# A change to a kernel

A Trainium2 kernel in raw Bass. Each change is traced through the code before it is run; then its result is given, and at the end why.

## The inputs

The reference program's inputs, by name, type and shape:

~~~text
x: float32 [1, 2048, 256]
ctx_768: float32 [1, 1601, 192]
mask_BxS2_bf1: bool [1, 1601]
L0_xattn_g_norm: float32 [256]
L0_xattn_null_kv: float32 [2, 64]
L0_xattn_Wq: float32 [256, 1024]
L0_xattn_Wkv: float32 [192, 2048]
L0_xattn_Wout: float32 [1024, 256]
L0_xattn_g_out: float32 [256]
L0_ffn_k0: bool [512, 1024]
L0_ffn_k1: bool [1024, 1024]
L0_ffn_k2: bool [1024, 256]
L0_ffn_s0: float32 []
L0_ffn_s1: float32 []
L0_ffn_s2: float32 []
~~~

## The kernel

This version passes the check below. Parts that the changes do not touch are left out, as marked.

~~~python
from contextlib import ExitStack
from itertools import islice
import concourse.bass as bass
from concourse import mybir
F32 = mybir.dt.float32
F32R = mybir.dt.float32r
U8 = mybir.dt.uint8
ALU = mybir.AluOpType
ACT = mybir.ActivationFunctionType
AX = mybir.AxisListType
P = 128
SEQ, DIM = 2048, 256
CTX, CDIM = 1601, 192
HEADS, HD = 16, 64
INNER = HEADS * HD
PAIRS = HEADS // 2
QT = SEQ // P
QB, QW = 4, 512
DC = DIM // P
KEYS = CTX + 1
KT = (KEYS + P - 1) // P
KPAD = KT * P
NULL_TILE, NULL_ROW = CTX // P, CTX % P
CAUG = CDIM + 2
C1 = CAUG - P
KCH = KPAD // 4
# ... lines 27 to 31 left out
SW = QW // 2
FF = 1024
# ... lines 34 to 45 left out
CT_N = (KT + 1) // 2
# ... lines 47 to 49 left out
V_CUT = 6 * P
PARTS = {0: [("T1", 0), ("T3", 0)], 1: [("W", 0)], 2: [("W", 1)], 3: [("T1", 1), ("T3", 1)]}
K_AT, Q_AT, MX_AT, L_AT, C_AT = (4, 5, 6, 10), (11, 14, 18, 19), (21, 3, 8, 16), (9, 15, 22, 2), (17, 18)
# ... lines 53 to 60 left out
    at = MXJ - 1 if plain else REST_AT[qb]
# ... lines 62 to 91 left out
        for job in jobs:
# ... lines 93 to 95 left out
        if last and c in C_AT:
# ... lines 97 to 102 left out
PLAN_LAST, X_LAST, Y_LAST, _ = plan_pair(False, True)
# ... lines 104 to 113 left out
        for job in (("XT", 2 * c), ("XT", 2 * c + 1), ("Q", c)):
# ... lines 115 to 118 left out
    for job in ahead:
# ... lines 120 to 124 left out
    for job in order:
        if job[0] in ("CT", "XT", "V", "P"):
# ... lines 127 to 155 left out
    return next(y for at in plan for y, job in at["spare"] if job == ("L", dn, qb))
def seeds_until(step):
    k, odd = divmod(step, 2)
    if k < ALL_BY_VECTOR:
        return k + 1, 2 * k + 1 + odd
    return ALL_BY_VECTOR + 2 * (k - ALL_BY_VECTOR) + 1 + odd, 2 * ALL_BY_VECTOR
# ... lines 162 to 172 left out
CHAIN_N = len(ORDER)
def rows(g):
    return slice(HD * g, HD * g + HD)
# ... lines 176 to 181 stand in the diff
    m_dram = nc.dram_tensor("m_scratch", [PAIRS, QB, 2, QW], F32, kind="Internal").ap()
    r_dram = nc.dram_tensor("r_scratch", [PAIRS, QB, 2, QW], F32, kind="Internal").ap()
    with ExitStack() as es:
        def psum(name, shape):
            return es.enter_context(nc.psum_tensor(name, shape, F32))
        def sem(name):
            return es.enter_context(nc.semaphore(name))
        start = (nc.sbuf_base + 63) // 64 * 64
        at = {"": start}
        def sb(name, shape, dt=F32, region=""):
            size = 1
            for n in shape[1:]:
                size *= n
            size = (size * (1 if dt == U8 else 4) + 63) // 64 * 64
            t = nc.alloc_sbuf_tensor_at(name, shape, dt, offset=at[region])
            at[region] += size
            return t
        ident = sb("ident", [P, P])
        ones = sb("ones", [P, HD])
# ... lines 201 to 205 left out
        keybias = sb("keybias", [P, KT])
        gcol = sb("gcol", [P, DC])
# ... lines 208 to 210 left out
        mx = sb("mx", [P, 2, HD])
        rowbuf = [sb(f"rowbuf{r}", [8, P]) for r in range(2)]
        at["shift"] = at[""]
        shift = [sb(f"shift{r}", [P, 2, QW]) for r in range(2)]
# ... lines 215 to 223 stand in the diff
            ql.append(sb(f"ql{u}", [P, SEQ], F32R))
            kh.append(sb(f"kh{u}", [P, KPAD], F32R))
            kl.append(sb(f"kl{u}", [P, KPAD], F32R))
# ... lines 227 to 243 stand in the diff
        wv0 = sb("wv0", [P, INNER], region="head")
        wv1 = sb("wv1", [P, INNER], region="head")
        vsb = [sb(f"vsb{r}", [P, INNER], region="head") for r in range(2)]
        ctxA = sb("ctxA", [P, KT, CAUG], region="head")
        assert at["head"] <= end_early
        xs = sb("xs", [P, QT, DIM], region="head")
        mask8 = sb("mask8", [KT, P], U8, region="head")
        maskf = sb("maskf", [KT, P], region="head")
        grow = sb("grow", [DC, P], region="head")
        m13 = sb("m13", [P, KT], region="head")
        st = sb("st", [P, QT, 6], region="head")
# ... lines 255 to 260 stand in the diff
        k2raw = sb("k2raw", [P, FK, DIM], U8, region="spent")
        gout = sb("gout", [P, DIM], region="spent")
        wo_sb = sb("wo_sb", [P, PAIRS, DIM], region="spent")
        at["sum"] = at["spent"]
        hf = [sb(f"hf{r}", [P, QW], region="spent") for r in range(2)]
        assert at["spent"] <= end_tail0, (at["spent"], end_tail0)
        xres = sb("xres", [P, QT, DIM], region="tail0")
        w0 = sb("w0", [P, DC, FF], F32R, region="tail0")
        w1 = [sb("w1_0", [P, FF], F32R, region="tail0")]
# ... lines 270 to 273 left out
        assert at["tail0"] <= end_spent, (at["tail0"], end_spent)
        at["late"] = end_all
        attn = [sb(f"attn{r}", [P, DIM], region="spent") for r in range(2)]
        assert at["spent"] <= end_tail0, (at["spent"], end_tail0)
        at["odd"] = end_all + (FK - 2) * FF * 4
        w1 += [sb(f"w1_{k}", [P, FF], F32R, region="late") for k in range(1, FK)]
        otb = sb("otb", [P, PAIRS, QW], region="late")
        acc_d = sb("acc_d", [P, 2, QW], region="sum")
# ... lines 282 to 292 stand in the diff
        ylo = sb("ylo", [P, DC, QW], F32R, region="tail1")
        h0hi = sb("h0hi", [P, FK, QW], F32R, region="tail1")
        assert at["tail1"] <= end_early
        h0lo = sb("h0lo", [P, FK, QW], F32R, region="tail1")
        assert at["tail1"] <= end_early + 3 * 2 * QW * 4
# ... lines 298 to 300 left out
        assert at["tail1"] <= end_all, (at["tail1"], end_all)
# ... lines 302 to 314 left out
        ps_tr = ps_c = [ps_s[0][:, g, :] for g in range(2)]
# ... lines 316 to 319 left out
        ld_ctx = [sem(f"ld_ctx{c}") for c in range(3)]
        ld_mask, ld_x, ld_g = sem("ld_mask"), [sem(f"ld_x{c}") for c in range(4)], sem("ld_g")
        ld_wv, ld_null_k = sem("ld_wv"), sem("ld_null_k")
# ... lines 323 to 328 stand in the diff
        null_set = sem("null_set")
        maskf_made, maskT_made, m13_made, keybias_made = sem("maskf_made"), sem("maskT_made"), sem("m13_made"), sem("keybias_made")
        flag_made = sem("flag_made")
        ctx_masked = sem("ctx_masked")
        tr_made, tr_free = sem("tr_made"), sem("tr_free")
# ... lines 334 to 338 left out
        w_loaded = [sem(f"w_loaded{u}") for u in range(2)]
# ... lines 340 to 386 left out
        def y_bank(c, j, pair):
            return ps_o[j % 2] if pair is None else ps_o[spare_bank(c)[0]]
        def slot(u, s):
            return (STEPS * u + s) % RING
        FIRST_PAIR, LAST_PAIR = (0, 0, 0), (PAIRS - 1, (PAIRS - 1) // 2, (PAIRS - 1) % 2)
        def after(pair):
            if pair is None:
# ... lines 394 to 396 left out
        def pair_loop(eng, body):
            body(FIRST_PAIR, PLAN_FIRST, True, False)
            for n in range(1, PAIRS - 1):
                body((n, n // 2, n % 2), PLAN, False, False)
            body(LAST_PAIR, PLAN_LAST, False, True)
        def turns_before(b):
            return 0 if isinstance(b, int) and b == 0 else 8 * b - 4
# ... lines 404 to 413 stand in the diff
            for h in range(2):
                tiles = slice(h * half, (h + 1) * half)
                sp.dma_start(ctxA[:, tiles, 0:CDIM], ctx_in[0, h * half * P:(h + 1) * half * P, :].rearrange("(t p) c -> p t c", p=P)).then_inc(ld_ctx[h], 16)
            sp.wait_ge(clear_ctx, 2)
            sp.dma_start(mask8[0:NULL_TILE, :], mask[0, 0:NULL_TILE * P].rearrange("(t p) -> t p", p=P)).then_inc(ld_mask, 16)
            sp.dma_start(mask8[NULL_TILE:KT, 0:NULL_ROW], mask[:, NULL_TILE * P:CTX]).then_inc(ld_mask, 16)
            sp.dma_start(ctxA[0:NULL_ROW, NULL_TILE, 0:CDIM], ctx_in[0, NULL_TILE * P:CTX, :]).then_inc(ld_ctx[2], 16)
            sp.dma_start(grow[:, :], g_norm.rearrange("(c p) -> c p", p=P)).then_inc(ld_gn, 16)
            def load_x(c):
                sp.dma_start(xs[:, 4 * c:4 * c + 4, :], x[0, c * QW:(c + 1) * QW, :].rearrange("(t p) d -> p t d", p=P)).then_inc(ld_x[c], 16)
# ... lines 424 to 446 stand in the diff
            def store_shift(n, qb):
                b = blocks(n, qb)
                sp.wait_ge(row_made, b + 1)
                sp.dma_start(m_dram[n, qb].rearrange("g (t w) -> (g t) w", w=P), rowbuf[qb % 2][:, :]).then_inc(shift_stored, 16)
            def spread_shift(n, qb):
# ... lines 452 to 457 left out
                sp.dma_start(shift[qb % 2][:, :, :], m_dram[n, qb].unsqueeze(0).broadcast_to([P, 2, QW])).then_inc(shift_set[qb], 16)
# ... lines 459 to 461 left out
            def store_sums(n, qb):
                b = blocks(n, qb)
                sp.wait_ge(s_copied, b + 1)
                for g in range(2):
                    sp.dma_start(s_dram[n, qb, g].rearrange("(h w) -> h w", w=SW), s_sb[g * HD:g * HD + HD:32, :]).then_inc(s_stored, 16)
# ... lines 467 to 474 left out
            def spread_rec(n, qb):
                b = blocks(n, qb)
                sp.wait_ge(r_stored, 16 * (b + 1))
                for g in range(2):
                    sp.dma_start(rb[rows(g), :], r_dram[n, qb, g, :].unsqueeze(0).broadcast_to([HD, QW])).then_inc(r_loaded, 16)
            def store_o(n, qb):
                sp.wait_ge(norm_done, blocks(n, qb) + 1)
                sp.dma_start(o_dram[n, :, qb * QW:(qb + 1) * QW], o_sb[qb % 2][:, :]).then_inc(o_stored[qb % 2], 16)
# ... lines 483 to 488 stand in the diff
                    store_v(job[1] // 2)
                    stores += 1
                    if stores == 1:
                        spread_shift(0, 0)
                elif job[0] == "MX":
# ... lines 494 to 496 left out
            sp.dma_start(vp[0][NULL_ROW:NULL_ROW + 1, NULL_TILE, :].rearrange("a (h d) -> a h d", h=2),
                         null_kv[1:2, :].unsqueeze(1).broadcast_to([1, 2, HD])).then_inc(v_loaded[0], 16)
            for r in range(2):
# ... lines 500 to 505 stand in the diff
                n, half, u = pair
                nn, nhalf, nu = after(pair)
                if not last:
                    sp.wait_ge(q_lo, QB * (n + 1))
                    sp.wait_ge(k_lo, 4 * (n + 1))
                    load_pair_weights(sp, nn, nu)
# ... lines 512 to 514 left out
                if not last:
                    sp.dma_start(vp[nu][:, :, :], v_dram[nn]).then_inc(v_loaded[nu], 16)
# ... lines 517 to 530 left out
                if last:
                    sp.wait_ge(o_stored[0], 16 * (2 * PAIRS - 1))
# ... lines 533 to 539 left out
                if last:
                    sp.wait_ge(y0_var, 2)
                    sp.wait_ge(o_stored[1], 16 * (2 * PAIRS - 1))
# ... lines 543 to 562 left out
            for r in range(2):
                sp.wait_ge(o_stored[r], 16 * 2 * PAIRS)
# ... lines 565 to 573 left out
        def _(gp):
            gp.memset(ctxA[:, NULL_TILE, :], 0.0).then_inc(clear_ctx, 1)
            gp.memset(mask8[:, :], 0).then_inc(clear_ctx, 1)
            gp.memset(ident[:, :], 0.0).then_inc(ident_made, 1)
            gp.wait_ge(ident_made, 1)
            gp.affine_select(out=ident[:, :], in_=ident[:, :], compare_op=ALU.not_equal, fill=1.0, base=0,
                             pattern=[[-1, P]], channel_multiplier=1).then_inc(ident_made, 1)
            gp.memset(ones[:, :], 1.0).then_inc(init, 1)
            gp.wait_ge(init, 1)
# ... lines 583 to 598 stand in the diff
            def add(n, u, qb, k):
                b = blocks(n, qb)
                chain, tiles = adds_of(b)[k]
                sum_to = acc_odd[:, :, :] if chain else acc[qb % 2][:, :, :]
                terms = [prob[:, slot(u, KT * qb + kt), :, :] for kt in tiles]
# ... lines 604 to 612 left out
                gp.tensor_tensor(sum_to, terms[0], terms[1], ALU.add).then_inc(sums_p, 1)
            def normalise_o(n, qb):
# ... lines 615 to 617 left out
                gp.tensor_tensor(o_sb[qb % 2][:, :], o_sb[qb % 2][:, :], rb[:, :], ALU.mult).then_inc(norm_done, 1)
            def root_of_block_0(r):
                gp.wait_ge(y0_var, 2 + r)
                gp.tensor_scalar(y0var[r][:, :], y0mv[r][:, :, 1], EPS, None, ALU.add).then_inc(y0_root, 1)
                gp.tensor_scalar(y0nm[r][:, :], y0mv[r][:, :, 0], -1.0, None, ALU.mult).then_inc(y0_root, 1)
# ... lines 623 to 625 left out
                gp.tensor_tensor(y0nm[r][:, :], y0nm[r][:, :], y0rs[r][:, :], ALU.mult).then_inc(y0_root, 1)
            def body(pair, plan, first, last):
                n, half, u = pair
                for qb in range(QB):
                    adds = adds_of(blocks(n, qb))
                    for k in range(len(adds)):
# ... lines 632 to 635 left out
                        add(n, u, qb, k)
                        if qb == 0 and k == 0 and not first:
                            normalise_o(n - 1, 2)
                    if qb == 0 and not first:
                        normalise_o(n - 1, 3)
# ... lines 641 to 649 stand in the diff
            def root(i, r, n):
                gp.wait_ge(cv_made, n + 1)
                gp.tensor_tensor(cve[i % 2][:, r:r + 1], cmv[i % 2][:, r, 1:2], epscol[:, :], ALU.add).then_inc(cve_made, 1)
# ... lines 653 to 663 left out
        def _(act):
            act.sem_inc(p_made, S_BUFS)
            act.sem_inc(f_free, 3)
            def spare(c, j, job, pair):
                at = y_count(j, pair)
                ps = y_bank(c, j, pair)
                if job[0] in "KQ":
                    nxt, _, nu = after(pair)
                    act.wait_ge(y_job_made, at + 1)
                    if job[0] == "K":
                        cols = slice(job[2] * KCH, (job[2] + 1) * KCH)
                        act.activation(kh[nu][:, cols], ps[:, 0:KCH], ACT.Copy).then_inc(k_hi, 1)
                    else:
                        cols = slice(job[2] * QW, (job[2] + 1) * QW)
                        act.activation(qh[nu][:, cols], ps[:, :], ACT.Copy).then_inc(q_hi, 1)
                elif job[0] == "MX":
# ... lines 680 to 685 left out
                    act.activation(rowbuf[qb % 2][:, :], ps[0:8, 0:P], ACT.Copy, scale=-1.0).then_inc(row_made, 1)
                    act.wait_ge(row_made, b + 1)
                    act.sem_inc(y_job_free, 1)
                else:
# ... lines 690 to 694 left out
                    act.activation(s_sb[:, :], ps[:, 0:SW], ACT.Copy).then_inc(s_copied, 1)
                    act.wait_ge(s_copied, b + 1)
                    act.sem_inc(y_job_free, 1)
            def copy_o(n, qb, first):
# ... lines 699 to 702 left out
                act.activation(o_sb[qb % 2][:, :], ps_o[qb % 2][:, :], ACT.Copy).then_inc(o_copied, 1)
            def evac_v(h):
                kt, half = h // 2, h % 2
                act.wait_ge(vh_made, h + 1)
                if half == 0 and kt >= 2:
                    act.wait_ge(v_stored[kt % 2], 16 * (kt // 2))
                    act.wait_ge(vp0_filled, kt - 1)
                act.activation(vsb[kt % 2][:, half * 512:(half + 1) * 512], ps_v[h % 2],
                               ACT.Copy).then_inc(vh_free, 1)
# ... lines 712 to 717 left out
            def high_part(what, r):
                cols = slice(V_CUT, KPAD) if r else slice(0, V_CUT)
                if what == "W":
                    act.wait_ge(ld_wv, 48)
                    act.activation(whi[r][:, :], (wv1 if r else wv0)[:, :], ACT.Copy).then_inc(v_hi, 1)
                elif what == "T1":
                    act.wait_ge(tr_free, CT_N)
                    act.activation(chi0[:, cols], cT0[:, cols], ACT.Copy).then_inc(v_hi, 1)
                else:
                    act.activation(c1[rows(0), cols], cT1[rows(0), cols], ACT.Copy).then_inc(v_hi, 1)
            act.wait_ge(init, 5)
            act.activation(preload[:, 0:1], epscol[:, :], ACT.Sqrt)
            for n, job in HEAD:
                if job[0] == "CT":
                    i = job[1]
                    tiles = min(2, KT - 2 * i)
                    cols = slice(2 * i * P, (2 * i + tiles) * P)
                    act.wait_ge(tr_made, i + 1)
                    act.activation(cT0[:, cols], ps_tr[i % 2][:, 0:tiles * P], ACT.Copy)
                    act.activation(cT1[:, cols], ps_tr[i % 2][0:C1, 2 * P:(2 + tiles) * P], ACT.Copy).then_inc(tr_free, 1)
                    if i >= CT_N - 2:
                        root()
                elif job[0] == "P":
                    high_part(*job[1:])
                elif job[0] == "XT":
                    t = 2 * job[1]
# ... lines 744 to 757 stand in the diff
                        act.wait_ge(gcol_made, 1)
            def load_ffn_weights(i):
                if i == 0:
                    act.wait_ge(k_lo, 4 * PAIRS)
                    act.wait_ge(q_lo, QB * PAIRS)
                    act.dma_start(k1raw[:, :, :], k1.rearrange("(c p) n -> p c n", p=P)).then_inc(ld_raw, 16)
                elif i == 1:
                    act.dma_start(k0raw[:, :, :], k0.rearrange("(c p) n -> p c n", p=P)).then_inc(ld_raw, 16)
                elif i == 2:
                    act.dma_start(k2raw[:, :, :], k2.rearrange("(c p) n -> p c n", p=P)).then_inc(ld_raw, 16)
                elif i == 3:
                    act.dma_start(wo_sb[:, :, :], wout.rearrange("(c p) n -> p c n", p=P)).then_inc(ld_wo, 16)
                else:
                    act.dma_start(gout[:, :], g_out.unsqueeze(0).broadcast_to([P, DIM])).then_inc(ld_gout, 16)
            def last_sums():
                act.wait_ge(y_job_made, y_count(Y_LAST, LAST_PAIR) + 1)
                act.wait_ge(s_stored, 32 * (QB * PAIRS - 1))
                act.activation(s_sb[:, :], ps_last[:, 0:SW], ACT.Copy).then_inc(s_copied, 1)
            def scale_block_0(r, tiles):
                act.wait_ge(y0_root, 4 * (r + 1))
                for t in tiles:
                    act.activation(y0[:, t, :], (xres if r else y0)[:, t, :], ACT.Identity, bias=y0nm[r][:, t:t + 1],
                                   scale=y0rs[r][:, t:t + 1]).then_inc(y0_scaled, 1)
            def seed(n, c):
                if CYCLES * n + c >= ALL_BY_VECTOR:
                    return
                for s in (2 * c, 2 * c + 1):
                    qb, kt = s // KT, s % KT
# ... lines 786 to 794 left out
                    act.activation(ps_s[s % S_BUFS][:, heads, :], shift[qb % 2][:, heads, :], ACT.Copy).then_inc(seeded_a, 1)
            def body(pair, plan, first, last):
# ... lines 797 to 799 left out
                for c in range(CYCLES):
                    for s in (2 * c, 2 * c + 1):
                        kt = s % KT
# ... lines 803 to 851 left out
            def round_y(b, t):
                act.wait_ge(t_made, turns_before(b) + t + 1)
                act.activation(yhi[:, :, t * P:(t + 1) * P], ps_t[t % 2][:, 0:DIM].rearrange("p (c q) -> p c q", c=DC),
                               ACT.Copy).then_inc(yhi_made, 1)
# ... lines 856 to 858 left out
            def relu(b, j, scale):
# ... lines 860 to 863 left out
                act.activation(hf[j % 2][:, :], ps_f[j % 3], ACT.Relu, scale=scale).then_inc(h_made, 1)
                act.wait_ge(h_made, 16 * b + j + 1)
                act.sem_inc(f_free, 1)
            def tail(b, with_next):
# ... lines 868 to 870 left out
                if start:
                    act.wait_ge(sums_p, sums_until(QB * PAIRS))
                for m in range(8):
                    if start and m in (3, 4):
                        half = slice(4 * (m - 3), 4 * (m - 2))
                        act.activation(w2[:, half, :], k2raw[:, half, :], ACT.Identity, bias=minus_one[:, :], scale=2.0).then_inc(w2_made, 1)
# ... lines 877 to 879 left out
                for m in range(DC):
                    j = 16 + m
                    act.wait_ge(f_made, 18 * b + j + 1)
                    act.activation(fT[m][:, :], ps_f[j % 3], ACT.Copy, scale=s2x8[:, :]).then_inc(fT_made, 1)
                    act.wait_ge(fT_made, DC * b + m + 1)
# ... lines 885 to 892 left out
        def _(dve):
# ... lines 894 to 898 left out
            dve.wait_ge(ld_mask, 32)
            dve.tensor_copy(maskf[:, :], mask8[:, :]).then_inc(maskf_made, 1)
            dve.wait_ge(maskT_made, 1)
# ... lines 902 to 909 stand in the diff
            dve.tensor_copy(gcol[:, :], ps_o[1][:, 0:DC]).then_inc(gcol_made, 1)
            for i in range(CT_N):
                if 2 * i == NULL_TILE:
                    dve.wait_ge(ld_ctx[2], 16)
                elif 2 * i % (NULL_TILE // 2) == 0:
                    dve.wait_ge(ld_ctx[4 * i // NULL_TILE], 16)
                for kt in range(2 * i, min(2 * i + 2, KT)):
                    masked = dve.tensor_scalar(ctxA[:, kt, 0:CDIM], ctxA[:, kt, 0:CDIM], m13[:, kt:kt + 1], None, ALU.mult)
# ... lines 918 to 926 left out
            def normalise(c):
# ... lines 928 to 931 left out
                for t in range(4 * c, 4 * c + 4):
                    dve.tensor_scalar(xs[:, t, :], xs[:, t, :], mv[:, t, 0:1], rs[:, t:t + 1],
                                      ALU.subtract, ALU.mult).then_inc(ln_out, 1)
            def rest_of_keys(c, j, pair):
                nxt, _, nu = after(pair)
                cols = slice(c * KCH, (c + 1) * KCH)
                ps = y_bank(K_AT[c], j, pair)
                dve.wait_ge(k_hi, 4 * nxt + c + 1)
                dve.tensor_tensor(kl[nu][:, cols], ps[:, 0:KCH], kh[nu][:, cols].bitcast(F32), ALU.subtract).then_inc(k_lo, 1)
                dve.wait_ge(k_lo, 4 * nxt + c + 1)
                dve.sem_inc(y_job_free, 1)
            def rest_of_queries(c, j, pair):
                nxt, _, nu = after(pair)
                cols = slice(c * QW, (c + 1) * QW)
                ps = y_bank(Q_AT[c], j, pair)
                dve.wait_ge(q_hi, QB * nxt + c + 1)
                dve.tensor_tensor(ql[nu][:, cols], ps[:, :], qh[nu][:, cols].bitcast(F32), ALU.subtract).then_inc(q_lo, 1)
                dve.wait_ge(q_lo, QB * nxt + c + 1)
                dve.sem_inc(y_job_free, 1)
            def maxima(j, job, pair, ps, halves=None):
                dn, qb, i, k = job
                at = x_count(j, pair)
                if k == 0 and pair is not None or qb:
                    dve.wait_ge(mx_made, blocks(0 if pair is None else pair[0] + dn, qb))
                dve.wait_ge(x_made, at + 1)
                if halves is not None:
                    g, h = halves
                    dve.reduce_max(mxh[:, g, i // MXF, i % MXF:i % MXF + 1], ps[:, g, 0:MXW], AX.X).then_inc(x_half_free, 1)
                    dve.reduce_max(mxh[:, h, i // MXF, i % MXF:i % MXF + 1], ps[:, h, 0:MXW], AX.X).then_inc(x_free, 1)
                elif i < MXJ - 1:
                    dve.reduce_max(mxh[:, :, i // MXF, i % MXF], ps[:, :, 0:MXW], AX.X).then_inc(x_free, 1)
                else:
                    dve.reduce_max(mxh[:, :, :, MXF], ps[:, :, 0:4 * MXR].rearrange("p g (t k) -> p g t k", k=MXR), AX.X).then_inc(x_free, 1)
                if k == MXJ - 1:
                    dve.wait_ge(x_free, at + 1)
                    if pair is None:
                        dve.wait_ge(init, 6)
# ... lines 969 to 975 left out
            def normalise_late(qb):
# ... lines 977 to 980 left out
                dve.tensor_tensor(o_sb[qb % 2][:, :], o_sb[qb % 2][:, :], rb[:, :], ALU.mult).then_inc(norm_done, 1)
# ... lines 982 to 988 left out
            def statistics_of_block_0(i, j):
                at = x_count(j, LAST_PAIR)
                dve.wait_ge(x_made, at + 1)
                dve.wait_ge(pv_done, RING + STEPS * (PAIRS - 1))
# ... lines 993 to 997 left out
                for t in range(2 * i, 2 * i + 2):
                    got = dve.bn_aggr(y0mv[0][:, t, :], y0st[:, t, :])
# ... lines 1000 to 1005 stand in the diff
                cols = slice(V_CUT, KPAD) if r else slice(0, V_CUT)
                if what == "W":
                    dve.tensor_tensor(wlo[r][:, :], (wv1 if r else wv0)[:, :], whi[r][:, :].bitcast(F32), ALU.subtract).then_inc(v_lo, 1)
                elif what == "T1":
                    dve.tensor_tensor(clo0[:, cols], cT0[:, cols], chi0[:, cols].bitcast(F32), ALU.subtract).then_inc(v_lo, 1)
                else:
                    dve.tensor_tensor(c1[rows(1), cols], cT1[rows(0), cols], c1[rows(0), cols].bitcast(F32), ALU.subtract).then_inc(v_lo, 1)
# ... lines 1013 to 1015 left out
            for j, job in HEAD:
                if job[0] == "K":
                    rest_of_keys(job[1], j, None)
                    if job[1] == 3:
                        statistics(2)
                        statistics(3)
                        for c in range(1, 4):
# ... lines 1023 to 1028 stand in the diff
                    maxima(j, job[1:], None, head_x(j))
            def attn_block_0(part):
                if part == 0:
# ... lines 1032 to 1034 left out
                    dve.tensor_tensor(y0[:, :, :], y0[:, :, :], gout[:, :].unsqueeze(1).broadcast_to([P, 4, DIM]), ALU.mult).then_inc(y0_step, 1)
                    return
                half = slice(2 * part - 2, 2 * part)
                dve.wait_ge(y0_step, 5)
                dve.tensor_tensor(xres[:, half, :], xres[:, half, :], y0[:, half, :], ALU.add).then_inc(y0_step, 1)
# ... lines 1040 to 1047 left out
            def split_small_weights(q):
                if q == 0:
                    dve.wait_ge(ld_raw, 48)
                    dve.wait_ge(ld_g, 48)
                    dve.wait_ge(pv_done, RING + STEPS * (PAIRS - 1))
                    dve.tensor_scalar(s2x8[:, :], scol[:, 2:3], 8.0, None, ALU.mult).then_inc(s2_made, 1)
                cols = slice(q * DIM, (q + 1) * DIM)
                dve.tensor_tensor(w0[:, :, cols], k0raw[:, 0:DC, cols], k0raw[:, DC:2 * DC, cols], ALU.subtract).then_inc(w0_made, 1)
            def seed(n, c):
                alone = CYCLES * n + c >= ALL_BY_VECTOR
                for s in (2 * c, 2 * c + 1) if alone else (2 * c,):
                    qb, kt = s // KT, s % KT
# ... lines 1060 to 1187 left out
        def _(pe):
# ... lines 1189 to 1194 left out
            def project_v(h, part):
                kt, half = h // 2, h % 2
                keys, cols = slice(kt * P, (kt + 1) * P), slice(half * 512, (half + 1) * 512)
# ... lines 1198 to 1207 left out
                else:
                    pe.matmul(ps_v[h % 2], c1[:, keys], whi[1][:, cols], start=False, stop=False)
                    pe.matmul(ps_v[h % 2], c1[:, keys], wlo[1][:, cols], start=False, stop=True).then_inc(vh_made, 1)
# ... lines 1211 to 1238 left out
            def spare(c, j, job, pair, plan=None):
                at = y_count(j, pair)
                ps = y_bank(c, j, pair)
                if pair is None:
# ... lines 1243 to 1245 left out
                    elif job[0] == "MX":
                        pe.wait_ge(y_job_free, at)
                    elif at >= 2:
                        pe.wait_ge(y_job_free, at - 1)
                else:
                    pe.wait_ge(y_job_free, at)
                    if plan[c]["third"] is not None:
# ... lines 1253 to 1256 left out
                if job[0] == "K":
                    nxt, nhalf, nu = after(pair)
                    i = job[2]
# ... lines 1260 to 1280 stand in the diff
                    n = 0 if pair is None else pair[0] + dn
                    pe.wait_ge(mx_made, blocks(n, qb) + 1)
                    if pair is None:
                        pe.wait_ge(init, 6)
                    pe.matmul(ps[0:HD, 0:P], mx[:, qb % 2, :], ident[:, :], start=True, stop=True).then_inc(y_job_made, 1)
                else:
                    _, dn, qb = job
                    sums(ps, pair[0] + dn, qb)
            def sums(ps, n, qb):
                b = blocks(n, qb)
                terms = [prob[:, slot(n % 2, KT * qb + kt), :, :] for kt in BY_TENSOR.get(b, ())] + [acc[qb % 2]]
                for i, term in enumerate(terms):
                    if i == len(terms) - 1:
                        pe.wait_ge(sums_p, sums_until(b + 1))
                    for q in range(4):
                        cols = slice(q % 2 * SW, (q % 2 + 1) * SW)
                        last = pe.matmul(ps[quarter(q), 0:SW], ones[:, 0:32], term[:, q // 2, cols], start=(i == 0), stop=(i == len(terms) - 1))
                last.then_inc(y_job_made, 1)
            for n, job in HEAD:
                if job[0] == "CT":
# ... lines 1301 to 1304 left out
                    if i >= 2:
                        pe.wait_ge(tr_free, i - 1)
# ... lines 1307 to 1310 left out
                    if i == CT_N - 1:
                        pe.wait_ge(tr_free, CT_N)
                elif job[0] == "XT":
# ... lines 1314 to 1317 left out
                    pe.wait_ge(tr_free, i - 1)
# ... lines 1319 to 1327 left out
                elif job[0] == "SA":
                    if n == HEAD_BESIDE_Q + 1:
                        pe.wait_ge(tr_free, CT_N + XT_N)
# ... lines 1331 to 1337 left out
            def scores(n, u, s):
                qb, kt = s // KT, s % KT
# ... lines 1340 to 1348 left out
            def values(n, u, s, plan, pair):
                qb, kt = s // KT, s % KT
# ... lines 1351 to 1359 left out
            def last_sums(u):
# ... lines 1361 to 1364 left out
                for i, term in enumerate(terms):
                    for q in range(4):
                        cols = slice(q % 2 * SW, (q % 2 + 1) * SW)
# ... lines 1368 to 1505 left out
~~~

## The check

Each version is built for the chip and then run in the instruction-level simulator with its race detector on. The run must end, and the outputs must be finite and agree with the reference within bounds. A version can fail by a data race, a semaphore race, a deadlock, NaN or inf, wrong values, a read of memory that it has not written, or a refusal by the build. The simulator fills memory that was never written with NaN and refuses most reads of bytes that still belong to an earlier tile.

## Change 1, to the kernel above

~~~diff
--- before.py
+++ after.py
@@ -176,6 +176,8 @@
 def quarter(q):
     return slice(32 * q, 32 * q + 32)
 def xattn_ffn_kernel(nc, x, ctx_in, mask, g_norm, null_kv, wq, wkv, wout, g_out, k0, k1, k2, s0, s1, s2, out):
+    wh_dram = nc.dram_tensor("wh_scratch", [PAIRS, P, 4, P], F32R, kind="Internal").ap()
+    wl_dram = nc.dram_tensor("wl_scratch", [PAIRS, P, 4, P], F32R, kind="Internal").ap()
     v_dram = nc.dram_tensor("v_scratch", [PAIRS, P, KT, P], F32, kind="Internal").ap()
     o_dram = nc.dram_tensor("o_scratch", [PAIRS, P, SEQ], F32, kind="Internal").ap()
     s_dram = nc.dram_tensor("s_scratch", [PAIRS, QB, 2, QW], F32, kind="Internal").ap()
@@ -215,9 +217,11 @@
         s8, r8 = sb("s8", [P, 8]), sb("r8", [P, 8])
         s_sb, rb = sb("s_sb", [P, SW]), sb("rb", [P, QW])
         o_sb = [sb(f"o_sb{r}", [P, QW]) for r in range(2)]
-        wqp = sb("wqp", [P, DC, P])
-        wkp0 = [sb(f"wkp0_{u}", [P, P]) for u in range(2)]
-        wkp1 = [sb(f"wkp1_{u}", [C1, P]) for u in range(2)]
+        wkp0 = sb("wkp0", [P, P])
+        wkp1 = sb("wkp1", [C1, P])
+        whp = sb("whp", [P, 4, P], F32R)
+        wlp = sb("wlp", [P, 3, P], F32R)
+        wln = sb("wln", [C1, P], F32R)
         qh, ql, kh, kl = [], [], [], []
         def operands(u):
             qh.append(sb(f"qh{u}", [P, SEQ], F32R))
@@ -227,17 +231,21 @@
         at["tail0"] = at[""]
         operands(0)
         at["spent"] = at["raw"] = end_spent = at[""]
-        xT = sb("xT", [P, DC, SEQ])
+        xlo = sb("xlo", [P, DC, SEQ], F32R)
         cT0 = sb("cT0", [P, KPAD])
+        at["c1n"] = at[""]
         cT1 = sb("cT1", [C1, KPAD])
+        c1n = sb("c1n", [C1, KPAD], F32R, region="c1n")
         end_tail0 = at["tail1"] = at["head"] = at[""]
         operands(1)
         end_early = at[""]
         prob = sb("prob", [P, RING, 2, QW])
         end_head = at[""]
+        at["wlo0"] = at[""]
         vp1 = sb("vp1", [P, KT, P])
         at["vp0"] = at[""]
         vp = [sb("vp0", [P, KT, P]), vp1]
+        at["whi"] = at[""]
         acc = [sb(f"acc{r}", [P, 2, QW]) for r in range(2)]
         end_all = at[""]
         assert end_all <= nc.sbuf_usable_end, end_all
@@ -255,6 +263,11 @@
         mv = sb("mv", [P, QT, 2], region="head")
         sd = sb("sd", [P, QT], region="head")
         rs = sb("rs", [P, QT], region="head")
+        null_ind = sb("null_ind", [P, KT], region="head")
+        nk, nkl = sb("nk", [1, P], region="head"), sb("nkl", [1, P], F32R, region="head")
+        at["wrest"] = at["head"]
+        wraw = sb("wraw", [P, 4, INNER], region="head")
+        wrest = sb("wrest", [P, 4, INNER], F32R, region="wrest")
         assert at["head"] <= end_head
         k0raw = sb("k0raw", [P, 2 * DC, FF], U8, region="spent")
         k1raw = sb("k1raw", [P, FK, FF], U8, region="spent")
@@ -282,11 +295,15 @@
         fT = [sb(f"fT{m}", [P, QW], region="shift") for m in range(DC)]
         at["parts"] = end_all
         chi0, clo0, c1 = [sb(name, [P, KPAD], F32R, region="parts") for name in ("chi0", "clo0", "c1")]
+        wst = [sb(f"wst{r}", [P, 4, P], F32R, region="parts") for r in range(2)]
+        nkh = sb("nkh", [1, P], F32R, region="parts")
         assert at["parts"] <= at["odd"]
-        at["parts"] = at["odd"] + FF * 4
-        whi = [sb(f"whi{r}", [P, INNER], F32R, region="parts") for r in range(2)]
-        wlo = [sb(f"wlo{r}", [P, INNER], F32R, region="parts") for r in range(2)]
-        assert at["parts"] <= at["late"]
+        at["xhi"] = at["odd"] + FF * 4
+        xhi = sb("xhi", [P, DC, SEQ], F32R, region="xhi")
+        assert at["xhi"] <= at["late"]
+        at["wlo1"] = at["odd"]
+        whi = [sb(f"whi{r}", [P, INNER], F32R, region="whi") for r in range(2)]
+        wlo = [sb(f"wlo{r}", [P, INNER], F32R, region=f"wlo{r}") for r in range(2)]
         acc_odd = sb("acc_odd", [P, 2, QW], region="odd")
         assert at["late"] <= nc.sbuf_usable_end, (at["late"], nc.sbuf_usable_end)
         yhi = sb("yhi", [P, DC, QW], F32R, region="tail1")
@@ -323,6 +340,8 @@
         init = sem("init")
         v_hi, v_lo, v_null, v_rest = sem("v_hi"), sem("v_lo"), sem("v_null"), sem("v_rest")
         vp0_filled = sem("vp0_filled")
+        ld_wraw, w_split, w_stored, x_hi, c1n_made = sem("ld_wraw"), sem("w_split"), sem("w_stored"), sem("x_hi"), sem("c1n_made")
+        ld_nk, nk_split, ld_nulls = sem("ld_nk"), sem("nk_split"), sem("ld_nulls")
         ld_gn, gT_made, gcol_made = sem("ld_gn"), sem("gT_made"), sem("gcol_made")
         ident_made = sem("ident_made")
         clear_ctx = sem("clear_ctx")
@@ -404,10 +423,9 @@
         def blocks(n, qb):
             return QB * n + qb
         def load_pair_weights(eng, n, u):
-            c = n * P
-            eng.dma_start(wqp[:, :, :], wq[:, bass.ds(c, P)].rearrange("(c p) n -> p c n", p=P)).then_inc(w_loaded[u], 16)
-            eng.dma_start(wkp0[u][:, :], wkv[0:P, bass.ds(c, P)]).then_inc(w_loaded[u], 16)
-            eng.dma_start(wkp1[u][0:CDIM - P, :], wkv[P:CDIM, bass.ds(c, P)]).then_inc(w_loaded[u], 16)
+            eng.dma_start(whp[:, :, :], wh_dram[n]).then_inc(w_loaded[u], 16)
+            eng.dma_start(wlp[:, :, :], wl_dram[n, :, 0:3, :]).then_inc(w_loaded[u], 16)
+            eng.dma_start(wln[0:CDIM - P, :], wl_dram[n, 0:CDIM - P, 3, :]).then_inc(w_loaded[u], 16)
         @block.sync
         def _(sp):
             half = NULL_TILE // 2
@@ -424,23 +442,35 @@
             load_x(0)
             sp.wait_ge(init, 4)
             row = CDIM - P
-            for u in range(2):
-                sp.dma_start(wkp1[u][row:row + 1, :].rearrange("a (h d) -> a h d", h=2),
-                             null_kv[0:1, :].unsqueeze(1).broadcast_to([1, 2, HD])).then_inc(ld_null_k, 16)
-            load_pair_weights(sp, 0, 0)
+            sp.dma_start(wkp1[row:row + 1, :].rearrange("a (h d) -> a h d", h=2),
+                         null_kv[0:1, :].unsqueeze(1).broadcast_to([1, 2, HD])).then_inc(ld_null_k, 16)
+            sp.dma_start(wkp0[:, :], wkv[0:P, 0:P]).then_inc(w_loaded[0], 16)
+            sp.dma_start(wkp1[0:CDIM - P, :], wkv[P:CDIM, 0:P]).then_inc(w_loaded[0], 16)
+            sp.dma_start(wraw[:, 0:DC, :], wq[:, :].rearrange("(c p) n -> p c n", p=P)).then_inc(w_loaded[0], 16)
             load_x(1)
             sp.dma_start(wv0[:, :], wkv[0:P, INNER:2 * INNER]).then_inc(ld_wv, 16)
             for r in range(2):
                 sp.dma_start(wv1[rows(r), :], wkv[P:CDIM, INNER:2 * INNER]).then_inc(ld_wv, 16)
             load_x(2)
             load_x(3)
+            sp.dma_start(wraw[:, 2, :], wkv[0:P, 0:INNER]).then_inc(ld_wraw, 16)
+            for r in range(2):
+                sp.dma_start(wraw[rows(r), 3, :], wkv[P:CDIM, 0:INNER]).then_inc(ld_wraw, 16)
+            sp.dma_start(nk[:, :].rearrange("a (h d) -> a h d", h=2),
+                         null_kv[0:1, :].unsqueeze(1).broadcast_to([1, 2, HD])).then_inc(ld_nk, 16)
             for c, s in enumerate((s0, s1, s2)):
                 sp.dma_start(scol[:, c:c + 1], s.unsqueeze(0).broadcast_to([P, 1])).then_inc(ld_g, 16)
+            def store_weights(n):
+                sp.wait_ge(w_split, 2 * n + 2)
+                sp.dma_start(wh_dram[n], wst[n % 2][:, :, :]).then_inc(w_stored, 16)
+                sp.dma_start(wl_dram[n], wrest[:, :, n * P:(n + 1) * P]).then_inc(w_stored, 16)
             def store_v(kt):
                 sp.wait_ge(vh_free, 2 * (kt + 1))
                 keys = slice(0, NULL_ROW if kt == NULL_TILE else P)
                 sp.dma_start(v_dram[:, keys, kt, :].rearrange("r p d -> p r d"),
                              vsb[kt % 2][keys, :].rearrange("p (r d) -> p r d", d=P)).then_inc(v_stored[kt % 2], 16)
+                if kt < PAIRS - 1:
+                    store_weights(kt + 1)
                 if kt == NULL_TILE:
                     sp.dma_start(v_dram[:, NULL_ROW + 1:P, kt, :].rearrange("r p d -> p r d"),
                                  vsb[kt % 2][NULL_ROW + 1:P, :].rearrange("p (r d) -> p r d", d=P)).then_inc(v_rest, 16)
@@ -483,6 +513,9 @@
             for g in range(2):
                 sp.dma_start(v_dram[:, NULL_ROW, NULL_TILE, rows(g)],
                              null_kv[1:2, :].broadcast_to([PAIRS, HD])).then_inc(v_null, 16)
+            sp.wait_ge(nk_split, 2)
+            sp.dma_start(wln[row:row + 1, :], nkh[:, :]).then_inc(ld_nulls, 16)
+            sp.dma_start(wln[row + 1:row + 2, :], nkl[:, :]).then_inc(ld_nulls, 16)
             stores = 1
             for _, job in HEAD:
                 if job[0] == "V" and job[1] % 2 and job[2]:
@@ -500,6 +533,7 @@
                 sp.wait_ge(v_stored[r], 16 * ((KT + 1 - r) // 2))
             sp.wait_ge(v_rest, 16)
             sp.wait_ge(v_null, 32)
+            sp.wait_ge(w_stored, 32 * (PAIRS - 1))
             def load_ot(b):
                 sp.dma_start(otb[:, :, :], o_dram[:, :, bass.ds(b * QW, QW)].rearrange("k p q -> p k q")).then_inc(ot_loaded, 16)
             def body(pair, plan, first, last):
@@ -583,16 +617,15 @@
             gp.wait_ge(ident_made, 2)
             gp.wait_ge(clear_ctx, 2)
             gp.sem_inc(init, 1)
-            for u in range(2):
-                gp.memset(wkp1[u][CDIM - P:C1, :], 0.0).then_inc(init, 1)
+            gp.memset(wkp1[CDIM - P:C1, :], 0.0).then_inc(init, 2)
             gp.wait_ge(init, 4)
             gp.memset(epscol[:, :], EPS)
             gp.memset(minus_one[:, :], -1.0)
             gp.memset(minus_half[:, :], -0.5)
             gp.memset(eps2col[:, :], EPS * EPS).then_inc(init, 1)
-            gp.memset(ctxA[:, 0:NULL_TILE, CDIM + 1:CAUG], 0.0).then_inc(null_set, 1)
-            gp.wait_ge(clear_ctx, 1)
-            gp.affine_select(out=ctxA[:, NULL_TILE, CDIM + 1:CAUG], in_=ctxA[:, NULL_TILE, CDIM + 1:CAUG],
+            gp.memset(null_ind[:, :], 0.0).then_inc(null_set, 1)
+            gp.wait_ge(null_set, 1)
+            gp.affine_select(out=null_ind[:, NULL_TILE:KT], in_=null_ind[:, NULL_TILE:KT],
                              compare_op=ALU.not_equal, fill=1.0, base=-NULL_ROW, pattern=[[0, 1]],
                              channel_multiplier=1).then_inc(null_set, 1)
             gp.memset(mx[:, :, :], 0.0).then_inc(init, 1)
@@ -641,9 +674,31 @@
                     if qb:
                         if qb < 3:
                             normalise_o(n, qb - 1)
+            def split_weights(n):
+                cols = slice(n * P, (n + 1) * P)
+                if n == 0:
+                    gp.wait_ge(w_loaded[0], 48)
+                    gp.tensor_copy(whp[:, 0:DC, :], wraw[:, 0:DC, cols]).then_inc(w_split, 1)
+                    gp.wait_ge(w_split, 1)
+                    gp.tensor_tensor(wlp[:, 0:DC, :], wraw[:, 0:DC, cols], whp[:, 0:DC, :].bitcast(F32), ALU.subtract).then_inc(w_split, 1)
+                    return
+                if n == 1:
+                    gp.wait_ge(ld_wraw, 48)
+                if n >= 3:
+                    gp.wait_ge(w_stored, 32 * (n - 2))
+                gp.tensor_copy(wst[n % 2][:, :, :], wraw[:, :, cols]).then_inc(w_split, 1)
+                gp.wait_ge(w_split, 2 * n + 1)
+                gp.tensor_tensor(wrest[:, :, cols], wraw[:, :, cols], wst[n % 2][:, :, :].bitcast(F32), ALU.subtract).then_inc(w_split, 1)
             gp.sem_inc(sums_p, 1)
             gp.wait_ge(init, 6)
+            split_weights(0)
+            gp.wait_ge(ld_nk, 16)
+            gp.tensor_copy(nkh[:, :], nk[:, :]).then_inc(nk_split, 1)
+            gp.wait_ge(nk_split, 1)
+            gp.tensor_tensor(nkl[:, :], nk[:, :], nkh[:, :].bitcast(F32), ALU.subtract).then_inc(nk_split, 1)
             for kt in range(KT):
+                if kt < PAIRS - 1:
+                    split_weights(kt + 1)
                 gp.wait_ge(vh_free, 2 * kt + 1)
                 gp.tensor_copy(vp[0][:, kt, :], vsb[kt % 2][:, 0:P]).then_inc(vp0_filled, 1)
             pair_loop(gp, body)
@@ -744,14 +799,16 @@
                     i = CT_N + job[1]
                     act.wait_ge(tr_made, i + 1)
                     for c in range(DC):
-                        copied = act.activation(xT[:, c, t * P:(t + 2) * P], ps_tr[i % 2][:, c * 2 * P:(c + 1) * 2 * P],
-                                                ACT.Copy, scale=gcol[:, c:c + 1])
-                    copied.then_inc(tr_free, 1)
+                        act.activation(xhi[:, c, t * P:(t + 2) * P], ps_tr[i % 2][:, c * 2 * P:(c + 1) * 2 * P],
+                                       ACT.Copy, scale=gcol[:, c:c + 1]).then_inc(x_hi, 1)
                 elif job[0] == "V":
                     if job[2]:
                         evac_v(job[1])
                         if job[1] in (2, 4):
                             root()
+                        if job[1] == 6:
+                            act.wait_ge(v_lo, 6)
+                            act.activation(c1n[:, :], cT1[:, :], ACT.Copy).then_inc(c1n_made, 1)
                 elif job[0] != "SA":
                     spare(0, n, ("MX", 0, 0) if job[0] == "MX" else (job[0], 0, job[1]), None)
                     if job == ("K", 3):
@@ -902,8 +959,9 @@
             dve.tensor_copy(m13[:, :], ps_o[0][:, 0:KT]).then_inc(m13_made, 1)
             dve.wait_ge(m13_made, 1)
             dve.wait_ge(null_set, 2)
+            dve.tensor_scalar(ctxA[:, :, CDIM + 1], m13[:, :], -1.0, 1.0, ALU.mult, ALU.add)
             dve.tensor_scalar(ctxA[:, :, CDIM], m13[:, :], -1.0, 1.0, ALU.mult, ALU.add).then_inc(flag_made, 1)
-            dve.tensor_tensor(keybias[:, :], m13[:, :], ctxA[:, :, CDIM + 1], ALU.add).then_inc(keybias_made, 1)
+            dve.tensor_tensor(keybias[:, :], m13[:, :], null_ind[:, :], ALU.add).then_inc(keybias_made, 1)
             dve.wait_ge(keybias_made, 1)
             dve.tensor_scalar(keybias[:, :], keybias[:, :], -1.0, -MASKED, ALU.add, ALU.mult).then_inc(keybias_made, 1)
             dve.wait_ge(gT_made, 1)
@@ -1000,6 +1058,13 @@
                 got.then_inc(y0_var, 1)
                 dve.wait_ge(y0_step, 2 * i + 2)
                 dve.sem_inc(x_free, 1)
+            def rest_of_x(k):
+                cols = slice(2 * k * P, 2 * (k + 1) * P)
+                for c in range(DC):
+                    dve.wait_ge(x_hi, DC * k + c + 1)
+                    rest = dve.scalar_tensor_tensor(xlo[:, c, cols], ps_tr[(CT_N + k) % 2][:, c * 2 * P:(c + 1) * 2 * P], gcol[:, c:c + 1],
+                                                    xhi[:, c, cols].bitcast(F32), ALU.mult, ALU.subtract)
+                rest.then_inc(tr_free, 1)
             low_parts = iter(range(1, 7))
             def low_part(what, r):
                 dve.wait_ge(v_hi, next(low_parts))
@@ -1023,6 +1088,8 @@
                             normalise(c)
                 elif job[0] == "P":
                     low_part(*job[1:])
+                elif job[0] == "XT":
+                    rest_of_x(job[1])
                 elif job[0] == "Q":
                     rest_of_queries(job[1], j, None)
                 elif job[0] == "SA":
@@ -1260,21 +1327,33 @@
                     if i == 0:
                         pe.wait_ge(w_loaded[nu], 48 * (nhalf + 1))
                         if pair is None:
-                            pe.wait_ge(ld_null_k, 32)
+                            pe.wait_ge(ld_null_k, 16)
                     cols = slice(i * KCH, (i + 1) * KCH)
-                    for g in range(2):
-                        pe.matmul(ps[rows(g), 0:KCH], wkp0[nu][:, rows(g)], cT0[:, cols], start=True, stop=False)
-                    for g in range(2):
-                        last = pe.matmul(ps[rows(g), 0:KCH], wkp1[nu][:, rows(g)], cT1[:, cols], start=False, stop=True)
+                    if pair is None:
+                        for g in range(2):
+                            pe.matmul(ps[rows(g), 0:KCH], wkp0[:, rows(g)], cT0[:, cols], start=True, stop=False)
+                        for g in range(2):
+                            last = pe.matmul(ps[rows(g), 0:KCH], wkp1[:, rows(g)], cT1[:, cols], start=False, stop=True)
+                    else:
+                        if i == 0:
+                            pe.wait_ge(c1n_made, 1)
+                            pe.wait_ge(ld_nulls, 32)
+                        pe.matmul(ps[:, 0:KCH], whp[:, 2, :], chi0[:, cols], start=True, stop=False)
+                        pe.matmul(ps[:, 0:KCH], whp[:, 2, :], clo0[:, cols], start=False, stop=False)
+                        pe.matmul(ps[:, 0:KCH], wlp[:, 2, :], chi0[:, cols], start=False, stop=False)
+                        pe.matmul(ps[:, 0:KCH], whp[:, 3, :], c1[:, cols], start=False, stop=False)
+                        last = pe.matmul(ps[:, 0:KCH], wln[:, :], c1n[:, cols], start=False, stop=True)
                     last.then_inc(y_job_made, 1)
                 elif job[0] == "Q":
                     i = job[2]
                     if pair is None:
+                        pe.wait_ge(w_split, 2)
                         pe.wait_ge(tr_free, CT_N + 2 * i + 2)
                     cols = slice(i * QW, (i + 1) * QW)
                     for k in range(DC):
-                        for g in range(2):
-                            last = pe.matmul(ps[rows(g), :], wqp[:, k, rows(g)], xT[:, k, cols], start=(k == 0), stop=(k == DC - 1))
+                        pe.matmul(ps[:, :], whp[:, k, :], xhi[:, k, cols], start=(k == 0), stop=False)
+                        pe.matmul(ps[:, :], whp[:, k, :], xlo[:, k, cols], start=False, stop=False)
+                        last = pe.matmul(ps[:, :], wlp[:, k, :], xhi[:, k, cols], start=False, stop=(k == DC - 1))
                     last.then_inc(y_job_made, 1)
                 elif job[0] == "MX":
                     _, dn, qb = job
~~~

### Trace

1. Hunks in order.
- DRAM: `wh_dram` and `wl_dram`.
- SBUF: single `wkp0`, `wkp1`, `whp`, `wlp`, `wln`; `xlo` replaces `xT`; `c1n` over `cT1`; `null_ind`, `nk`, `nkl`, `wraw` in "head", with `wrest` over `wraw`; `wst`, `nkh` in "parts"; `xhi` at odd+4096; `whi` over `acc`, `wlo0` over `vp1`, `wlo1` over `acc_odd`.
- Semaphores: `ld_wraw`, `w_split`, `w_stored`, `x_hi`, `c1n_made`, `ld_nk`, `nk_split`, `ld_nulls`.
- SP: pair weights from DRAM, `store_weights`, null rows, and a wait for `w_stored` 224.
- GpSimd: one memset with inc 2, `null_ind`, `split_weights`, the null split.
- ACT: XT writes `xhi` and counts `x_hi`; `c1n` after V job 6.
- DVE: second flag column, `rest_of_x`, which now frees `ps_tr`.
- PE: K and Q as float32r products.

2. Space. FK is 8 for FF 1024, so odd = end_all + 24576. Parts: 3·6656 = 19968, `wst` 4096 gives 24064, `nkh` 512 gives 24576. The first assert holds with equality. `xhi` starts at 28672 and ends at 45056; late is 7·4096 + 16384 = 45056, equal again. Head: `wv0`, `wv1` and two `vsb` 16384, `ctxA` 10112 makes 26496, under 29696. Then `xs` gives 42880, the small tiles 44736, `null_ind`, `nk`, `nkl` 45824, `wraw` 62208. This needs RING of at least 8; RING is left out. Nothing printed refuses it.

3. Is `init` still counted right? `ones` 1, `sem_inc` 2, memset with 2 gives 4, and SP waits for 4. The columns and `mx` then give 5 and 6. The total is unchanged. The skill overview speaks of compute semaphores stepping by 1; no printed builder rule refuses 2.

4. Null columns. NULL_TILE = 12, NULL_ROW = 65, KT = 13. `null_ind[:, 12:13]` gets 1 at partition 65 after `gp.wait_ge(null_set, 1)`, and DVE reads it after `null_set` 2. `ctxA[:, :, CDIM + 1]` now holds the flag, so c1n rows 64 and 65 multiply `nkh` and `nkl`, giving the null key. For pair 0, row 65 of `wkp1` is zero. The products hi·hi, hi·lo, lo·hi are all present: `wraw[rows(r), 3, :]` doubles the weight rows for the two halves of `c1`. The arithmetic is right.

5. Pair weights. The first pair counts 3·16 on `w_loaded[0]`: `wkp0`, `wkp1`, `wraw`. Pair 1 uses `w_loaded[1]` to 48, pair 2 `w_loaded[0]` to 96. May the single `whp` be overwritten while PE reads it? `sp.wait_ge(q_lo, QB * (n + 1))` and `sp.wait_ge(k_lo, 4 * (n + 1))` follow all reads of pair n's weights. Pair 1's load also follows `w_stored` 224. Closed for first, middle and last trips.

6. Null split: SP waits `nk_split` 2 after issuing the load of `nk`, and GpSimd needs only `init` 6, `w_loaded[0]` 48 and `ld_nk` 16. All those loads are ahead on SP, so no cycle is seen.

7. `c1n` overwrites `cT1` in place. ACT waits `v_lo` 6, which ends DVE's reads. PE's pair 0 K reads end before if the four K jobs precede V 6 in HEAD; that order is left out, though ACT's own K copies would then carry the wait.

8. XT by hand, k = 0, i = CT_N = 7. ACT reads `ps_tr[1][:, 0:256]` with `x_hi` 1, then `ps_tr[1][:, 256:512]` with `x_hi` 2. DVE at c = 0 does `dve.wait_ge(x_hi, DC * k + c + 1)`, that is 1, and reads `ps_tr[1][:, 0:256]`. Can both reads run together? `ps_tr` is `ps_s[0][:, g, :]`, whose g-slice is used as 512 fp32, one 2 KiB bank. After `x_hi` 1 ACT's next read of that bank is free to run, and DVE's read of the same bank and quadrants starts as well. Nothing orders the pair. The Trainium skill's PSUM page says two engines on one bank and quadrant collide, reads against reads and disjoint columns included. The `x_hi` 2 wait protects only c = 1. The same happens at k = 1 (bank 0) and k = 7. ACT carries straight on from the first read to the second, so the overlap is the ordinary schedule.

9. `w_stored`. GpSimd at n = 3 waits 32 and rewrites `wst[1]`, which store 1 reads. SP may already have issued store 2, whose two DMAs add to the same count, since SP waits only `vh_free` 4 and `w_split` 6. The skill's DMA page warns that two DMAs in flight on one semaphore can fill each other's count. Hence 32 need not mean store 1 has landed. At n = 7 the wait for 160 has the same weakness against store 6. This is a second fault: a wait that different increments can meet, leaving `wst` unprotected.

10. `wrest` lies 16128 to 32512 bytes into `prob`, slots 3 to 7. The DMA reading it for n = 7 is only waited for by SP with `w_stored` 224. GpSimd waits at most 160. ACT's V job 24 waits `v_stored[0]` 96 and `vp0_filled` 11, which orders GpSimd's split. Does ACT's write of slots 3 to 7 in pair 0 wait on anything SP does after 224? The ring code is left out and no printed line shows it, so this stays a suspicion of a further data race.

11. `wlo` and `whi` over `vp1`, `acc`, `acc_odd`: `vp1` is loaded after all V stores, which follow every V product. `acc` writes need probabilities made by ACT after HEAD. `chi0`, `clo0`, `c1` now live through pair 6; w1 comes after `act.wait_ge(k_lo, 4 * PAIRS)`. These close. `clear_ctx` still precedes `null_set` on GpSimd.

12. Weighing: values and counts come out right and no deadlock appears. The bank overlap of step 8 arises in the first XT job and on nearly any schedule, if the detector counts two reads. The shared count of step 9 comes at the third V tile, and step 10 later still; both also expose memory. The forecast is a data race, with a semaphore race on `w_stored` the nearest alternative.

Verdict before the run: it fails with a data race (chance of passing: 27 in 100).

### Result

The version was refused by the build.

~~~text
ValueError: only gpsimd can initiate dmas that cast (dtypes that differ, or float32r to float32r), but attempted to cast in_=AP(tensor=SBTensorHandle(name='nkh_149', shape=VecI64([1, 128]), dtype=dt.float32r, base_partition=0, manual_sbuf_range=(207552, 208064), manual_base_name='nkh', donated_from=None), offset=0, ap=[[128, 1], [1, 128]], const_val=None, runtime_checks=(), dep_tracking_offset=None) to out=AP(tensor=SBTensorHandle(name='wln_76', shape=VecI64([66, 128]), dtype=dt.float32r, base_partition=0, manual_sbuf_range=(39616, 40128), manual_base_name='wln', donated_from=None), offset=8192, ap=[[128, 1], [1, 128]], const_val=None, runtime_checks=(), dep_tracking_offset=None)
  line 1582, in kernel: xattn_ffn_kernel(nc, *args, out)
  line 429, in xattn_ffn_kernel: @block.sync
  line 517, in _: sp.dma_start(wln[row:row + 1, :], nkh[:, :]).then_inc(ld_nulls, 16)
~~~

## Trying a fix

The message says that only gpsimd may start a DMA that casts, and that float32r to float32r counts as one. Line 517, added by the change, copies `nkh` to `wln` from SP; both are float32r. The `nkl` copy, both stores of `store_weights` and the three loads of `load_pair_weights` make the same slip. A repair must issue DMAs into float32r tiles from GpSimd, so that the matmul operands stay float32r writes. The scratch tensors can be float32, so that the stores on SP are plain copies. `w_next` keeps the two issuers' counts apart. The moves also need their reads closed: `nkl` and `wrest` lie under `prob` (step 10). Steps 8 and 9 name an unordered bank read and a count on `w_stored` that two stores can fill; one wait each mends them.

~~~diff
--- before.py
+++ after.py
@@ -177,6 +177,6 @@
     return slice(32 * q, 32 * q + 32)
 def xattn_ffn_kernel(nc, x, ctx_in, mask, g_norm, null_kv, wq, wkv, wout, g_out, k0, k1, k2, s0, s1, s2, out):
-    wh_dram = nc.dram_tensor("wh_scratch", [PAIRS, P, 4, P], F32R, kind="Internal").ap()
-    wl_dram = nc.dram_tensor("wl_scratch", [PAIRS, P, 4, P], F32R, kind="Internal").ap()
+    wh_dram = nc.dram_tensor("wh_scratch", [PAIRS, P, 4, P], F32, kind="Internal").ap()
+    wl_dram = nc.dram_tensor("wl_scratch", [PAIRS, P, 4, P], F32, kind="Internal").ap()
     v_dram = nc.dram_tensor("v_scratch", [PAIRS, P, KT, P], F32, kind="Internal").ap()
     o_dram = nc.dram_tensor("o_scratch", [PAIRS, P, SEQ], F32, kind="Internal").ap()
@@ -343,4 +343,5 @@
         ld_wraw, w_split, w_stored, x_hi, c1n_made = sem("ld_wraw"), sem("w_split"), sem("w_stored"), sem("x_hi"), sem("c1n_made")
         ld_nk, nk_split, ld_nulls = sem("ld_nk"), sem("nk_split"), sem("ld_nulls")
+        w_next = [sem(f"w_next{u}") for u in range(2)]
         ld_gn, gT_made, gcol_made = sem("ld_gn"), sem("gT_made"), sem("gcol_made")
         ident_made = sem("ident_made")
@@ -424,7 +425,7 @@
             return QB * n + qb
         def load_pair_weights(eng, n, u):
-            eng.dma_start(whp[:, :, :], wh_dram[n]).then_inc(w_loaded[u], 16)
-            eng.dma_start(wlp[:, :, :], wl_dram[n, :, 0:3, :]).then_inc(w_loaded[u], 16)
-            eng.dma_start(wln[0:CDIM - P, :], wl_dram[n, 0:CDIM - P, 3, :]).then_inc(w_loaded[u], 16)
+            eng.dma_start(whp[:, :, :], wh_dram[n]).then_inc(w_next[u], 16)
+            eng.dma_start(wlp[:, :, :], wl_dram[n, :, 0:3, :]).then_inc(w_next[u], 16)
+            eng.dma_start(wln[0:CDIM - P, :], wl_dram[n, 0:CDIM - P, 3, :]).then_inc(w_next[u], 16)
         @block.sync
         def _(sp):
@@ -463,6 +464,8 @@
             def store_weights(n):
                 sp.wait_ge(w_split, 2 * n + 2)
-                sp.dma_start(wh_dram[n], wst[n % 2][:, :, :]).then_inc(w_stored, 16)
-                sp.dma_start(wl_dram[n], wrest[:, :, n * P:(n + 1) * P]).then_inc(w_stored, 16)
+                if n > 1:
+                    sp.wait_ge(w_stored, 32 * (n - 1))
+                sp.dma_start(wh_dram[n], wst[n % 2][:, :, :].bitcast(F32)).then_inc(w_stored, 16)
+                sp.dma_start(wl_dram[n], wrest[:, :, n * P:(n + 1) * P].bitcast(F32)).then_inc(w_stored, 16)
             def store_v(kt):
                 sp.wait_ge(vh_free, 2 * (kt + 1))
@@ -514,7 +517,4 @@
                 sp.dma_start(v_dram[:, NULL_ROW, NULL_TILE, rows(g)],
                              null_kv[1:2, :].broadcast_to([PAIRS, HD])).then_inc(v_null, 16)
-            sp.wait_ge(nk_split, 2)
-            sp.dma_start(wln[row:row + 1, :], nkh[:, :]).then_inc(ld_nulls, 16)
-            sp.dma_start(wln[row + 1:row + 2, :], nkl[:, :]).then_inc(ld_nulls, 16)
             stores = 1
             for _, job in HEAD:
@@ -543,5 +543,4 @@
                     sp.wait_ge(q_lo, QB * (n + 1))
                     sp.wait_ge(k_lo, 4 * (n + 1))
-                    load_pair_weights(sp, nn, nu)
                 if not first:
                     store_o(n - 1, 2)
@@ -660,4 +659,11 @@
             def body(pair, plan, first, last):
                 n, half, u = pair
+                if not last:
+                    nn, _, nu = after(pair)
+                    if first:
+                        gp.wait_ge(w_stored, 32 * (PAIRS - 1))
+                    gp.wait_ge(q_lo, QB * (n + 1))
+                    gp.wait_ge(k_lo, 4 * (n + 1))
+                    load_pair_weights(gp, nn, nu)
                 for qb in range(QB):
                     adds = adds_of(blocks(n, qb))
@@ -697,4 +703,8 @@
             gp.wait_ge(nk_split, 1)
             gp.tensor_tensor(nkl[:, :], nk[:, :], nkh[:, :].bitcast(F32), ALU.subtract).then_inc(nk_split, 1)
+            gp.wait_ge(nk_split, 2)
+            gp.dma_start(wln[CDIM - P:CDIM - P + 1, :], nkh[:, :]).then_inc(ld_nulls, 16)
+            gp.dma_start(wln[CDIM - P + 1:C1, :], nkl[:, :]).then_inc(ld_nulls, 16)
+            gp.wait_ge(ld_nulls, 32)
             for kt in range(KT):
                 if kt < PAIRS - 1:
@@ -852,4 +862,6 @@
                     act.activation(ps_s[s % S_BUFS][:, heads, :], shift[qb % 2][:, heads, :], ACT.Copy).then_inc(seeded_a, 1)
             def body(pair, plan, first, last):
+                if first:
+                    act.wait_ge(w_stored, 32 * (PAIRS - 1))
                 n, half, u = pair
                 if first:
@@ -1062,5 +1074,5 @@
                 cols = slice(2 * k * P, 2 * (k + 1) * P)
                 for c in range(DC):
-                    dve.wait_ge(x_hi, DC * k + c + 1)
+                    dve.wait_ge(x_hi, DC * (k + 1))
                     rest = dve.scalar_tensor_tensor(xlo[:, c, cols], ps_tr[(CT_N + k) % 2][:, c * 2 * P:(c + 1) * 2 * P], gcol[:, c:c + 1],
                                                     xhi[:, c, cols].bitcast(F32), ALU.mult, ALU.subtract)
@@ -1326,7 +1338,9 @@
                     i = job[2]
                     if i == 0:
-                        pe.wait_ge(w_loaded[nu], 48 * (nhalf + 1))
                         if pair is None:
+                            pe.wait_ge(w_loaded[0], 48)
                             pe.wait_ge(ld_null_k, 16)
+                        else:
+                            pe.wait_ge(w_next[nu], 48 * (nhalf + nu))
                     cols = slice(i * KCH, (i + 1) * KCH)
                     if pair is None:
~~~

Every printed DMA into a float32r tile now starts on GpSimd, and the stores are float32 on both sides. Loads keep the waits on `q_lo` and `k_lo`; pair 1 waits for 48 on `w_next[1]`, pair 2 for 48 on `w_next[0]`, pair 3 for 96. SBUF totals are unchanged. The new waits look free of a cycle, but the left-out ring and HEAD order may hide another race, most likely around `c1n` or the tiles under `prob`. Chance of passing: 57 in 100.

The patched version passed the check.

The run confirms that the patched build accepts the DMAs and that the check finds no fault; it was not run on a chip. The patch cures the fault. No run tested the waits for steps 8 and 9 alone. On SP each weight store now waits for the earlier ones, and ACT's first pair waits for all of them. The "must" is unproven: float32 views on both sides also avoid a cast by the message's rule. Step 10 names `wrest`, not `nkl`.

## Why change 1 failed

The Trainium skill's DMA page decides it: a float32r source is read as float32, so a float32r destination always casts, and a cast needs the GpSimd queue. Equal dtypes on the two sides therefore do not help.

Before the change `load_pair_weights` filled `wqp`, `wkp0` and `wkp1`, all float32. Only compute instructions wrote the float32r tiles in the printed lines, such as `qh`, `kh` and `whi`.

On a chip. The build refuses this version, so no program exists and nothing reaches a chip.

The trace in hindsight. No step tested the new DMAs for dtype. Step 1 listed "pair weights from DRAM, `store_weights`, null rows", step 5 checked only counts and reuse of `whp`, and step 6 only the order around `nk_split`. The `F32R` declarations beside the `sp.dma_start` lines showed the slip. Step 12's forecast of a data race was therefore wrong: the build refused the version before any race could show.

Two other findings recount correctly, though the build stopped before either could be tested. In step 8, `dve.wait_ge(x_hi, DC * k + c + 1)` does let DVE read a bank that ACT is still reading; the patched version waits for `DC * (k + 1)`. In step 9, store 2 can help fill the 32, and store 6 the 160. Those increments are ordered neither after GpSimd's wait nor after the ones it counts. The patched version makes SP wait for the earlier stores before it issues the next.

Step 10 raised a suspicion about `wrest`. The patched version adds a wait on ACT for all the weight stores, and the run does not show whether other lines already gave that order.

To carry over. When a change moves buffers or DRAM scratch to float32r, check each `dma_start` on a queue other than GpSimd for a float32r destination: matching float32r on both sides still counts as a cast.
